# A change to a kernel

A Trainium2 kernel in raw Bass for eight cores. Each change is traced through the code before it is run; then its result is given, and at the end why.

## The inputs

From the reference program:

~~~python
kernel_name = 'mk_prb_d1_jaxref_2048_d0d6b7'
def setup_inputs(seed: int = 0):
    np.random.seed(seed)
    _w = jnp.asarray
    def _L0_attn_setup():
        import jax, jax.numpy as jnp
        import numpy as np
        D_MODEL = 2048
        N_HEADS = 16
        N_KV = 4
        D_HEAD = D_MODEL // N_HEADS
        N_GROUPS = N_HEADS // N_KV
        THETA = 10000.0
        def bitlinear(x, W):
            sw = jnp.mean(jnp.abs(W)) + 1e-05
            Wq = jnp.clip(jnp.round(W / sw), -1.0, 1.0) * sw
            sx = 127.0 / jnp.clip(jnp.max(jnp.abs(x), axis=-1, keepdims=True), 1e-05, None)
            xq = jnp.clip(jnp.round(x * sx), -128.0, 127.0) / sx
            return jnp.einsum('bsd,od->bso', xq, Wq)
        def rope_tables(seq, d_head, dtype=jnp.float32):
            freqs = 1.0 / THETA ** (jnp.arange(0, d_head, 2, dtype=dtype) / d_head)
            t = jnp.arange(seq, dtype=dtype)
            ang = jnp.outer(t, freqs)
            return (jnp.cos(ang), jnp.sin(ang))
        def apply_rope(x, cos, sin):
            c = cos[None, None]
            s = sin[None, None]
            x1, x2 = jnp.split(x, 2, axis=-1)
            return jnp.concatenate([x1 * c - x2 * s, x2 * c + x1 * s], axis=-1)
        key = jax.random.key(seed)
        ks = jax.random.split(key, 5)
        return {'x': jax.random.normal(ks[0], (2, 2048, D_MODEL), jnp.float32), 'Wq': jax.random.normal(ks[1], (D_MODEL, D_MODEL), jnp.float32) * 0.02, 'Wk': jax.random.normal(ks[2], (N_KV * D_HEAD, D_MODEL), jnp.float32) * 0.02, 'Wv': jax.random.normal(ks[3], (N_KV * D_HEAD, D_MODEL), jnp.float32) * 0.02, 'Wo': jax.random.normal(ks[4], (D_MODEL, D_MODEL), jnp.float32) * 0.02}
    _L0_attn_in = _L0_attn_setup()
    def _L0_ffn_setup():
        import jax, jax.numpy as jnp
        import numpy as np
        HIDDEN = 2048
        INTER = 5632
        B, S = (2, 2048)
        def _ternary(key, shape):
            return jax.random.randint(key, shape, -1, 2).astype(jnp.float32)
        key = jax.random.key(seed)
        ks = jax.random.split(key, 7)
        x = jax.random.normal(ks[0], (B, S, HIDDEN), dtype=jnp.float32)
        gate_w = _ternary(ks[1], (INTER, HIDDEN))
        up_w = _ternary(ks[2], (INTER, HIDDEN))
        down_w = _ternary(ks[3], (HIDDEN, INTER))
        gate_s = jax.random.uniform(ks[4], (INTER,), minval=0.01, maxval=0.1, dtype=jnp.float32)
        up_s = jax.random.uniform(ks[5], (INTER,), minval=0.01, maxval=0.1, dtype=jnp.float32)
        down_s = jax.random.uniform(ks[6], (HIDDEN,), minval=0.01, maxval=0.1, dtype=jnp.float32)
        return {'x': x, 'gate_w': gate_w, 'up_w': up_w, 'down_w': down_w, 'gate_s': gate_s, 'up_s': up_s, 'down_s': down_s}
    _L0_ffn_in = _L0_ffn_setup()
    _d = {
        "L0_attn_x": _L0_attn_in["x"],
        "L0_attn_Wq": _L0_attn_in["Wq"],
        "L0_attn_Wk": _L0_attn_in["Wk"],
        "L0_attn_Wv": _L0_attn_in["Wv"],
        "L0_attn_Wo": _L0_attn_in["Wo"],
        "L0_ffn_gate_w": _L0_ffn_in["gate_w"],
        "L0_ffn_up_w": _L0_ffn_in["up_w"],
        "L0_ffn_down_w": _L0_ffn_in["down_w"],
        "L0_ffn_gate_s": _L0_ffn_in["gate_s"],
        "L0_ffn_up_s": _L0_ffn_in["up_s"],
        "L0_ffn_down_s": _L0_ffn_in["down_s"],
    }
    _x0 = _d["L0_attn_x"]
    _d["L0_attn_x"] = jax.random.normal(jax.random.fold_in(jax.random.key(seed), 1), (4, 4096, 2048), dtype=_x0.dtype)
    del _x0
    return _d
~~~

## The kernel

This version passes the check below. Parts that the changes do not touch are left out, as marked.

~~~python
import numpy as np
import ml_dtypes
import concourse.bass as bass
import concourse.mybir as mybir
from concourse.bass import broadcast_tensor_aps
from concourse.bass_utils import run_bass_kernel_spmd
from contextlib import ExitStack
F32 = mybir.dt.float32
BF16 = mybir.dt.bfloat16
AF = mybir.ActivationFunctionType
ALU = mybir.AluOpType
AX = mybir.AxisListType
B, S, D, NH, NKV, DH, IFF = 4, 4096, 2048, 16, 4, 128, 5632
TOWN = 2048
# ... lines 15 to 17 left out
NB = TOWN // 128
SCALE = float(np.float32(1.0) / np.float32(np.sqrt(np.float32(DH))))
C1 = 12582912.0
# ... lines 21 to 24 left out
class Chain:
    def __init__(self, eng, sem):
        self.eng, self.sem, self.n = eng, sem, 0
    def step(self, ins):
        ins.then_inc(self.sem, 1)
        self.n += 1
    def settle(self):
        if self.n:
            self.eng.wait_ge(self.sem, self.n)
def build_program():
# ... lines 35 to 53 left out
    tern = scratch("tern", [40, 128, D], BF16)
    xq_scr = scratch("xq_scr", [32, 128, D], BF16)
    q_scr = scratch("q_scr", [NB, 128, NH * 128], BF16)
    res_scr = scratch("res_scr", [NDT, 128, TOWN], F32)
    root = ExitStack()
    def sem(name):
        return root.enter_context(nc.semaphore(name))
    def sb(name, shape, dt, stack=None, side=None):
        return (stack or root).enter_context(nc.sbuf_tensor(name, shape, dt, side=side))
# ... lines 63 to 65 left out
    ident_f = sb("ident_f_s", [128, 128], F32)
# ... lines 67 to 71 left out
    ones = consts[:, 0:128]
# ... lines 73 to 114 left out
    for k, tl in enumerate(list(range(8)) + list(range(16, 32))):
# ... lines 116 to 129 left out
    s_const = sem("s_const")
    def phase_ffn():
        st = ExitStack()
        s_x = [sem(f"f_x{i}") for i in range(8)]
        s_w = [sem(f"f_w{i}") for i in range(8)]
        s_grp, s_sg, s_hd, s_dev = sem("f_grp"), sem("f_sg"), sem("f_hd"), sem("f_dev")
        s_nb, s_xnb, s_tr, s_ev0, s_ev1 = (sem("f_nb"), sem("f_xnb"), sem("f_tr"), sem("f_ev0"),
                                           sem("f_ev1"))
        s_bl = [sem("f_bl0"), sem("f_bl1")]
        s_bs = [sem("f_bs0"), sem("f_bs1")]
        s_red, s_xn, s_sx, s_u, s_q = sem("f_red"), sem("f_xn"), sem("f_sx"), sem("f_u"), sem("f_q")
        s_acc, s_pm, s_sw, s_v = sem("f_acc"), sem("f_pm"), sem("f_sw"), sem("f_v")
        s_var, s_std = sem("f_var"), sem("f_std")
        s_xT = [sem("f_xT0"), sem("f_xT1")]
        s_rs = [sem("f_rs0"), sem("f_rs1")]
        with st:
# ... lines 146 to 148 left out
            ring = [sb(f"f_ring{i}", [128, 16, 128], BF16, st) for i in range(8)]
# ... lines 150 to 160 left out
            mx = sb("f_mx", [128, 1], F32, st)
# ... lines 162 to 170 left out
            with nc.Block() as block:
                @block.gpsimd
                def _(e):
                    for n, (half, m, i, j) in enumerate(pieces):
# ... lines 175 to 187 left out
                        e.dma_start(out=dst, in_=src).then_inc(s_w[n % 8], 16)
                @block.sync
                def _(e):
# ... lines 191 to 211 left out
                    def bg_store(s):
                        kind, k = task_at[s]
                        q = tq_no[s]
                        e.wait_ge(s_q, q + 1)
# ... lines 216 to 250 left out
                def _(t):
                    def transposes(k):
                        t.wait_ge(s_xnb, k + 1)
                        for g in range(2):
                            if k:
                                t.wait_ge((s_ev0, s_ev1)[g], k)
                            for j in range(8):
                                tr = t.transpose(ptr[g][:, j * 128:(j + 1) * 128],
                                                 xnb[k % 2][:, (g * 8 + j) * 128:(g * 8 + j + 1) * 128],
                                                 ident_bf[:])
                            tr.then_inc(s_tr, 1)
                    def have(piece):
                        n = pidx[piece]
                        t.wait_ge(s_w[n % 8], 16 * (n // 8 + 1))
# ... lines 265 to 268 left out
                    for half in range(2):
                        for e, (i, tc) in enumerate(entries[half]):
                            E = half * NE + e
# ... lines 272 to 281 left out
                            for dt in range(NDT):
                                mm = t.matmul(pg[E % 2][:], wt[:, dt, :],
                                              xnT[:, dt, tc * 512:(tc + 1) * 512],
                                              start=(dt == 0), stop=(dt == NDT - 1))
                            mm.then_inc(s_grp, 1)
# ... lines 287 to 291 left out
                            for dt in range(NDT):
                                mm = t.matmul(pu[E % 2][:], wt[:, dt, :],
                                              xnT[:, dt, tc * 512:(tc + 1) * 512],
                                              start=(dt == 0), stop=(dt == NDT - 1))
                            mm.then_inc(s_grp, 1)
# ... lines 297 to 302 left out
                        for h in range(NDT):
                            s = half * (NIT + NDT) + NIT + h
                            n = half * NDT + h
                            for j in range(3):
                                wt = have((half, "d", h, j))
                                for tc in range(2):
# ... lines 309 to 316 left out
                                    for it in range(last):
                                        mm = t.matmul(dbank(h, tc)[:], wt[:, it, :],
# ... lines 319 to 321 left out
                                    mm.then_inc(s_grp, 1)
# ... lines 323 to 325 left out
                def _(a):
# ... lines 327 to 332 left out
                    def norm(k):
                        a.wait_ge(s_nb, k + 1)
                        if k >= 2:
                            a.wait_ge(s_tr, 2 * (k - 1))
                        a.activation(xnb[k % 2][:], x0[:, k * D:(k + 1) * D], AF.Identity,
                                     bias=nb[:, k:k + 1], scale=rstd[:, k:k + 1]).then_inc(s_xnb, 1)
                    def evac(k):
                        a.wait_ge(s_tr, 2 * k + 2)
                        c = k % 8
                        a.activation(xnT[:, 8:16, c * 128:(c + 1) * 128],
                                     ptr[1][:].rearrange("p (a b) -> p a b", b=128),
                                     AF.Identity).then_inc(s_ev1, 1)
                    def silu(half, e):
                        E = half * NE + e
# ... lines 347 to 352 left out
                    def bg(s):
# ... lines 354 to 359 left out
                        if kind == "T":
                            a.wait_ge(s_sx, kind_no[s] + 1)
                            if is_norm(s):
                                kk = s - 36
                                a.wait_ge(s_tr, 2 * (kk - 1))
# ... lines 365 to 368 left out
                        else:
                            a.wait_ge(s_sw, 1)
                            a.wait_ge(s_bl[n % 2], 16 * (n // 2 + 1))
                            if q:
                                a.wait_ge(s_q, q)
# ... lines 374 to 404 left out
                def _(v):
# ... lines 406 to 426 left out
                    def evac(k):
                        v.wait_ge(s_tr, 2 * k + 1)
                        c = k % 8
                        v.tensor_copy(xnT[:, 0:8, c * 128:(c + 1) * 128],
                                      ptr[0][:].rearrange("p (a b) -> p a b", b=128)
                                      ).then_inc(s_ev0, 1)
                    def gate_up(half, e):
                        E = half * NE + e
# ... lines 435 to 440 left out
                    def down(half, h):
                        n = half * NDT + h
                        v.wait_ge(s_xT[n % 2], 16 * (n // 2 + 1))
                        for tc in range(2):
                            v.wait_ge(s_grp, after_d[(half, h, tc)])
                            sl = slice(tc * 512, (tc + 1) * 512)
                            v.scalar_tensor_tensor(xTt[n % 2][:, sl], dbank(h, tc)[:],
                                                   c_ds[:, h:h + 1], xTt[n % 2][:, sl],
                                                   ALU.mult, ALU.add).then_inc(s_dev, 1)
# ... lines 450 to 462 left out
                    def bg_second(s):
# ... lines 464 to 470 left out
                        v.tensor_scalar(xnf[:], xw[load_no[s] % 2][:], mv[m % 2][:, 0:1], r,
                                        ALU.subtract, ALU.mult).then_inc(s_xn, 1)
# ... lines 473 to 480 left out
                    def bg_last(s):
# ... lines 482 to 487 left out
                        if task_at[s][0] == "T":
                            v.tensor_scalar(xqb[q % 2][:], xnf[:], C1, None, ALU.subtract
                                            ).then_inc(s_q, 1)
                        else:
# ... lines 492 to 494 left out
                            v.tensor_scalar(xqb[q % 2][:], xqb[q % 2][:], 1.0, None, ALU.min
                                            ).then_inc(s_q, 1)
                    def weight_sums():
# ... lines 498 to 501 left out
                        v.tensor_scalar(acc[:], acc[:], 1.0, None, ALU.mult).then_inc(s_acc, 1)
# ... lines 503 to 519 left out
                    for half in range(2):
                        for e in range(NE):
# ... lines 522 to 534 left out
                            if half == 0 and e < 4:
# ... lines 536 to 538 left out
                                evac(4 + e)
# ... lines 540 to 542 left out
                        for h in range(NDT):
# ... lines 544 to 549 left out
                            if is_norm(s - 1):
                                evac(s - 1 - 36)
# ... lines 552 to 554 left out
    kT = sb("kT", [128, NKV, S], BF16, kv_stack, side="right")
    vaug = sb("vaug", [128, 32, NKV, VW], BF16, kv_stack, side="right")
    def phase_kvq():
        groups, pieces2, base, pend = [], [], {}, []
        for c in range(8):
            base[c] = len(pieces2)
            pieces2 += list(range(24 if c < 4 else 8))
# ... lines 562 to 564 left out
        gidx = {g: n for n, g in enumerate(groups)}
        for c in range(8):
# ... lines 567 to 572 stand in the diff
        s_w = [sem(f"k_w{i}") for i in range(8)]
        s_xq = [sem(f"k_xq{i}") for i in range(4)]
        s_cs, s_tr, s_ev, s_mm, s_rp, s_va, s_ad = (sem("k_cs"), sem("k_tr"), sem("k_ev"),
                                                    sem("k_mm"), sem("k_rp"), sem("k_va"),
                                                    sem("k_ad"))
        s_dg, s_bc, s_tab, s_sc, s_v = (sem("k_dg"), sem("k_bc"), sem("k_tab"), sem("k_sc"),
                                        sem("k_v"))
        s_one, s_f = sem("k_one"), sem("k_f")
        s_qs = [sem("k_qs0"), sem("k_qs1")]
        with st:
            ring = [sb(f"k_ring{i}", [128, 16, 128], BF16, st) for i in range(8)]
            xqT = [sb(f"k_xqT{i}", [128, NDT, 512], BF16, st) for i in range(2)]
            xqt = [sb(f"k_xqt{i}", [128, D], BF16, st) for i in range(4)]
# ... lines 586 to 589 left out
            qst = [sb(f"k_qst{i}", [128, 4, NH, 128], BF16, st) for i in range(2)]
            dg = sb("k_dg", [128, 512], F32, st)
# ... lines 592 to 594 left out
            pbc = ps("k_bc", [128, 512], F32, st)
            pgr = [ps(f"k_pg{i}", [128, 512], F32, st) for i in range(5)]
# ... lines 597 to 624 stand in the diff
                    e.wait_ge(s_qs[1], 32)
                @block.tensor
                def _(t):
                    def transposes(T):
                        tl, g = T // 2, T % 2
                        t.wait_ge(s_xq[tl % 4], 16 * (tl // 4 + 1))
                        if T >= 2:
                            t.wait_ge(s_ev, T - 1)
                        for j in range(8):
                            tr = t.transpose(ptr[g][:, j * 128:(j + 1) * 128],
                                             xqt[tl % 4][:, (g * 8 + j) * 128:(g * 8 + j + 1) * 128],
                                             ident_bf[:])
                        tr.then_inc(s_tr, 1)
                    def scale_rows(c):
                        t.wait_ge(s_dg, c + 1)
                        t.matmul(pbc[:], ones, dg[:], start=True, stop=True).then_inc(s_bc, 1)
                    for T in range(8):
                        transposes(T)
                    scale_rows(0)
                    for G, g in enumerate(groups):
                        m, c, h = g
                        pos = G - gidx[("k", c, 0)]
                        ng = 24 if c < 4 else 8
                        if pos == 0:
# ... lines 649 to 655 left out
                        if m == "v":
                            for j in range(4):
                                n = base[c] + 4 + j
                                if h == 0:
                                    t.wait_ge(s_w[n % 8], 16 * (n // 8 + 1))
                                wt = ring[n % 8][:].rearrange("p a b -> p (a b)")
                                for jj in range(4):
                                    mm = t.matmul(pgr[G % 5][:],
# ... lines 664 to 667 left out
                        else:
                            n = base[c] + (h if m == "k" else 8 + h)
                            t.wait_ge(s_w[n % 8], 16 * (n // 8 + 1))
                            for dt in range(NDT):
                                mm = t.matmul(pgr[G % 5][:], ring[n % 8][:, dt, :],
                                              xqT[c % 2][:, dt, :], start=(dt == 0),
                                              stop=(dt == NDT - 1))
                        mm.then_inc(s_mm, 1)
# ... lines 676 to 683 stand in the diff
                        tl, g = T // 2, T % 2
                        c = tl // 4
                        a.wait_ge(s_tr, T + 1)
                        a.activation(xqT[c % 2][:, g * 8:(g + 1) * 8,
                                                (tl % 4) * 128:(tl % 4 + 1) * 128],
                                     ptr[g][:].rearrange("p (a b) -> p a b", b=128),
                                     AF.Identity).then_inc(s_ev, 1)
                    a.activation(sqf[:], sqf[:], AF.Sqrt, scale=SCALE).then_inc(s_f, 1)
                    for T in range(8):
                        evac(T)
                    a.wait_ge(s_sc, 1)
                    for G, (m, c, h) in enumerate(groups):
                        pos = G - gidx[("k", c, 0)]
                        ng = 24 if c < 4 else 8
                        if m == "v":
                            tl = 4 * c + h
                            a.wait_ge(s_mm, G + 1)
# ... lines 701 to 708 stand in the diff
                    def diag(c):
                        if c:
                            v.wait_ge(s_bc, c)
                        for j in range(4):
                            i = v.tensor_scalar(dg[:, j * 128:(j + 1) * 128], ident_f[:],
                                                stokf[:, 4 * c + j:4 * c + j + 1], None, ALU.mult)
                        i.then_inc(s_dg, 1)
                    def tables(c):
                        v.wait_ge(s_cs, 16 * (c + 1))
                        v.wait_ge(s_bc, c + 1)
                        v.tensor_tensor(tab[c % 2][:, 0:512], csr[:, 0:512], pbc[:], ALU.mult)
                        v.tensor_tensor(tab[c % 2][:, 512:1024], csr[:, 512:1024], pbc[:],
                                        ALU.mult).then_inc(s_tab, 1)
                    v.wait_ge(s_f, 1)
                    ch.step(v.tensor_scalar(stokf[:], stok[:], sqf[:], None, ALU.mult))
                    v.tensor_scalar(stokv[:], stok[:], swt[:, 2:3], None, ALU.mult).then_inc(s_sc, 1)
# ... lines 725 to 727 left out
                    for G, g in enumerate(groups):
                        m, c, h = g
                        pos = G - gidx[("k", c, 0)]
                        if m != "v":
                            r = rope_no[g]
                            if pos == 0:
# ... lines 734 to 739 left out
                            v.tensor_tensor(rb[r % 2][0:64, :], pb[64:128, :], tb[64:128, 512:1024],
                                            ALU.mult)
                            v.tensor_tensor(rb[r % 2][64:128, :], pb[0:64, :], tb[0:64, 512:1024],
                                            ALU.mult).then_inc(s_rp, 1)
                        if c + 1 < 8:
                            if pos == 3:
                                diag(c + 1)
                            if pos == 5:
                                tables(c + 1)
                @block.gpsimd
                def _(e):
                    e.memset(vaug[:, :, :, DH:VW], 1.0).then_inc(s_one, 1)
                    e.dma_start(out=csr[:], in_=cs_in[0]).then_inc(s_cs, 16)
                    for g in groups:
# ... lines 754 to 764 left out
                        else:
                            if c >= 2 and h == 0:
                                e.wait_ge(s_qs[c % 2], 16)
                            e.tensor_tensor(qst[c % 2][:, :, h, :],
                                            ra[r % 2][:].rearrange("p (b q) -> p b q", q=128),
# ... lines 770 to 784 stand in the diff
            fill[at + 2] += [("bc", i, 0)]
# ... lines 786 to 792 stand in the diff
            fill[lo + k * (hi - lo) // (256 - keep)].append(("op", c, k))
        tail = [("op", c, k) for k in range(256 - keep, 256)] + tail
    tail += [("op", 3, k) for k in range(256)]
    bank_of, ord_of, nuse, held, prev = {}, {}, [0, 0], None, 1
    for it in [x for n in range(NP + 2) for x in fill[n]] + tail:
# ... lines 798 to 806 left out
        prev = bnk
        if kind == "op":
# ... lines 809 to 837 stand in the diff
            pv = [ps(f"a_pv{i}", [128, 512], F32, st) for i in range(2)]
            pm = [ps(f"a_pm{i}", [128, 512], F32, st) for i in range(2)]
            with nc.Block() as block:
# ... lines 841 to 850 stand in the diff
                        c, h = k // 16, k % 16
                        e.dma_start(out=res[k % 4][:], in_=res_scr[h, :, c * 512:(c + 1) * 512]
                                    ).then_inc(s_r[k % 4], 16)
                    def store(k):
                        c, h = k // 16, k % 16
# ... lines 856 to 868 stand in the diff
                    for i in range(4):
                        e.wait_ge(s_o[i], 16 * 16)
                @block.tensor
                def _(t):
                    def beside(it):
                        kind, c, k = it
                        use = ("op", c, k // 16) if kind == "op" else it
                        b = bank_of[use]
                        if kind != "op" or k % 16 == 0:
# ... lines 878 to 909 stand in the diff
                            t.wait_ge(s_msk, u + 1)
                        for hb in range(2):
                            if first and u:
                                t.wait_ge((s_c0, s_c1)[hb], u)
                            for half in range(2):
                                tile = tt + 16 * half
                                for g in (2 * hb, 2 * hb + 1):
                                    o = (g % 2) * VW
                                    mm = t.matmul(pv[hb][:, o:o + DH + 1],
                                                  pp[n % 4][:, half * 512 + g * 128:
                                                            half * 512 + (g + 1) * 128],
                                                  vaug[:, tile, kv, 0:DH + 1],
                                                  start=(first and half == 0 and g % 2 == 0),
                                                  stop=(last and half == 1 and g % 2 == 1),
                                                  skip_group_check=True)
                            if hb == 0 and last:
                                mm.then_inc(s_pv0, 1)
                        mm.then_inc(s_use, 1)
                    for n in range(NP + 2):
# ... lines 929 to 942 stand in the diff
                            beside(it)
                        if n >= 2:
                            attend(n - 2)
                    for it in tail:
# ... lines 947 to 960 stand in the diff
                @block.vector
                def _(v):
                    ch = Chain(v, s_v)
                    def evac(it):
                        kind, c, k = it
                        if kind == "op" and k % 16 != 15:
                            return
                        use = ("op", c, k // 16) if kind == "op" else it
                        b = bank_of[use]
                        if kind == "tr":
                            v.wait_ge(s_mp[b], mp_no[use])
                            v.tensor_copy(cqT[(c // 4) % 2][:, k * 8:(k + 1) * 8,
                                                           (c % 4) * 128:(c % 4 + 1) * 128],
                                          pm[b][:].bitcast(BF16)
                                          .rearrange("p (a b) -> p a b", b=128)).then_inc(s_me[b], 1)
                        elif kind == "bc":
                            v.wait_ge(s_mp[b], mp_no[use])
                            v.tensor_copy(bcs[(c // 4) % 2][:, (c % 4) * 128:(c % 4 + 1) * 128],
                                          pm[b][:, 0:128]).then_inc(s_me[b], 1)
                        else:
                            n = c * 16 + k // 16
                            v.wait_ge(s_og, n + 1)
# ... lines 983 to 995 stand in the diff
                                      pv[0][:, 0:2 * VW].rearrange("p (a b) -> p a b", b=VW)
                                      [:, :, 0:DH + 1]).then_inc(s_c0, 1)
# ... lines 998 to 1000 left out
                                      [:, :, 0:DH + 1]).then_inc(s_c1, 1)
# ... lines 1002 to 1021 stand in the diff
                                                    ALU.max, ALU.mult))
                            ch.settle()
                            ch.step(v.reciprocal(rsx[:, 2:3], rsx[:, 1:2]))
                            ch.step(v.tensor_tensor(rsx[:, 3:4], rsx[:, 1:2], swt[:, 3:4], ALU.mult))
                            ch.settle()
# ... lines 1027 to 1041 stand in the diff
                            for it in fill[n]:
# ... lines 1043 to 1052 stand in the diff
                            p4 = pp[n % 4][:].rearrange("p (a h q) -> p a h q", a=2, h=4)
                            a2, b2 = broadcast_tensor_aps(
                                p4, mask[:].rearrange("p a (o q) -> p a o q", o=1))
                            v.tensor_tensor(p4, a2, b2, ALU.mult).then_inc(s_msk, 1)
                    for it in tail:
                        evac(it)
# ... lines 1059 to 1084 left out
def kernel(L0_attn_x, L0_attn_Wq, L0_attn_Wk, L0_attn_Wv, L0_attn_Wo,
# ... lines 1086 to 1110 left out
    for core in range(8):
# ... lines 1112 to 1120 left out
        in_maps.append(dict(
# ... lines 1122 to 1126 left out
            ident_f=ident, consts=consts,
# ... lines 1128 to 1135 left out
~~~

## The check

Each version is built for the chip and then run in the instruction-level simulator with its race detector on. The run must end, and the outputs must be finite and agree with the reference within bounds. A version can fail by a data race, a semaphore race, a deadlock, NaN or inf, wrong values, a read of memory that it has not written, or a refusal by the build. The simulator fills memory that was never written with NaN and refuses most reads of bytes that still belong to an earlier tile.

## Change 1, to the kernel above

~~~diff
--- before.py
+++ after.py
@@ -567,6 +567,10 @@
             pend += [gidx[("k", c, h)] + 1 for h in range(4)] + [gidx[("v", c, 3)] + 1] * 4
             if c < 4:
                 pend += [gidx[("q", c, h)] + 1 for h in range(16)]
+        def turn(pos, ng):
+            first = max(0, ng - 9)
+            at = [first + max(0, k - (ng == 8)) for k in range(8)]
+            return [k for k in range(8) if at[k] == pos]
         rope_no = {g: n for n, g in enumerate(g for g in groups if g[0] != "v")}
         v_no = {g: n for n, g in enumerate(g for g in groups if g[0] == "v")}
         st = ExitStack()
@@ -597,28 +601,29 @@
             with nc.Block() as block:
                 @block.sync
                 def _(e):
-                    def xq_loads(c):
-                        for tl in range(4 * c, 4 * c + 4):
-                            if tl >= 4:
-                                e.wait_ge(s_tr, 2 * (tl - 3))
-                            e.dma_start(out=xqt[tl % 4][:], in_=xq_scr[tl]
-                                        ).then_inc(s_xq[tl % 4], 16)
+                    def xq_load(tl):
+                        if tl >= 4:
+                            e.wait_ge(s_tr, 2 * (tl - 3))
+                        e.dma_start(out=xqt[tl % 4][:], in_=xq_scr[tl]).then_inc(s_xq[tl % 4], 16)
                     def q_store(c):
                         e.wait_ge(s_ad, rope_no[("q", c, NH - 1)] + 1)
                         e.dma_start(out=q_scr[4 * c:4 * c + 4].rearrange("b p f -> p b f"),
                                     in_=qst[c % 2][:].rearrange("p b h q -> p b (h q)")
                                     ).then_inc(s_qs[c % 2], 16)
-                    xq_loads(0)
+                    for tl in range(4):
+                        xq_load(tl)
                     for c in range(8):
-                        for k in range(24 if c < 4 else 8):
+                        ng = 24 if c < 4 else 8
+                        for k in range(ng):
                             n = base[c] + k
                             if n >= 8:
                                 e.wait_ge(s_mm, pend[n - 8])
-                            tl = k if k < 8 else k
                             e.dma_start(out=ring[n % 8][:].rearrange("p a b -> p (a b)"),
-                                        in_=tern[tl]).then_inc(s_w[n % 8], 16)
-                        if c + 1 < 8:
-                            xq_loads(c + 1)
+                                        in_=tern[k]).then_inc(s_w[n % 8], 16)
+                            if c + 1 < 8:
+                                for j, at in enumerate((1, 3, 4, 4)):
+                                    if k == ng - 8 + at:
+                                        xq_load(4 * (c + 1) + j)
                         if 1 <= c <= 4:
                             q_store(c - 1)
                     e.wait_ge(s_qs[0], 32)
@@ -676,8 +681,8 @@
                         if c + 1 < 8:
                             if pos == 5:
                                 scale_rows(c + 1)
-                            if pos >= ng - 8:
-                                transposes(8 * (c + 1) + pos - (ng - 8))
+                            for T in turn(pos, ng):
+                                transposes(8 * (c + 1) + T)
                 @block.scalar
                 def _(a):
                     def evac(T):
@@ -701,8 +706,9 @@
                             a.activation(vaug[:, tl, :, 0:128],
                                          pgr[G % 5][:].rearrange("p (a b) -> p a b", b=128),
                                          AF.Identity, scale=stokv[:, tl:tl + 1]).then_inc(s_va, 1)
-                        if c + 1 < 8 and pos >= ng - 8:
-                            evac(8 * (c + 1) + pos - (ng - 8))
+                        if c + 1 < 8:
+                            for T in turn(pos, ng):
+                                evac(8 * (c + 1) + T)
                 @block.vector
                 def _(v):
                     ch = Chain(v, s_v)
@@ -770,15 +776,20 @@
                                             rb[r % 2][:].rearrange("p (b q) -> p b q", q=128),
                                             ALU.add).then_inc(s_ad, 1)
     phase_kvq()
-    pairs = [(i, kv, t) for i in range(NB) for kv in range(NKV) for t in range(i + 1)]
+    order = [3, 0, 2, 1] + list(range(4, NB))
+    units = [(i, kv) for two in ((3, 0), (2, 1)) for kv in range(NKV) for i in two]
+    units += [(i, kv) for i in range(4, NB) for kv in range(NKV)]
+    pos_of = {i: n for n, i in enumerate(order)}
+    unit_no = {u: n for n, u in enumerate(units)}
+    pairs = [(i, kv, t) for i, kv in units for t in range(i + 1)]
     NP = len(pairs)
     blk_first = [min(n for n, p in enumerate(pairs) if p[0] == i) for i in range(NB)]
     blk_last = [max(n for n, p in enumerate(pairs) if p[0] == i) for i in range(NB)]
     TR_LAG, OP_LAG = 10, 14
     fill = {n: [] for n in range(NP + 64)}
     tail = []
-    for i in range(NB):
-        at = blk_last[i] + TR_LAG
+    for i in order:
+        at = blk_last[i] + TR_LAG + 3 * (i in (0, 1))
         if at + 2 < NP + 2:
             fill[at] += [("tr", i, 0)]
             fill[at + 1] += [("tr", i, 1)]
@@ -786,7 +797,7 @@
         else:
             tail += [("tr", i, 0), ("tr", i, 1), ("bc", i, 0)]
     for c in range(3):
-        lo = blk_last[4 * c + 3] + OP_LAG
+        lo = max(blk_last[4 * c:4 * c + 4]) + OP_LAG + 3 * (c == 0)
         hi = blk_last[4 * c + 7] + (TR_LAG if c < 2 else 0)
         keep = 0 if c < 2 else 32
         for k in range(256 - keep):
@@ -809,29 +820,29 @@
             held = bnk
     def phase_attn():
         st = ExitStack()
-        s_q = [sem("a_q0"), sem("a_q1")]
+        s_q = [sem(f"a_q{i}") for i in range(4)]
         s_sc, s_exp, s_msk, s_pv0, s_use = (sem("a_sc"), sem("a_exp"), sem("a_msk"), sem("a_pv0"),
                                             sem("a_use"))
         s_c0, s_c1, s_v, s_cq, s_dg = sem("a_c0"), sem("a_c1"), sem("a_v"), sem("a_cq"), sem("a_dg")
         s_mp = [sem("a_mp0"), sem("a_mp1")]
         s_me = [sem("a_me0"), sem("a_me1")]
-        s_w = [sem(f"a_w{i}") for i in range(8)]
+        s_w = [sem(f"a_w{i}") for i in range(6)]
         s_r = [sem(f"a_r{i}") for i in range(4)]
         s_o = [sem(f"a_o{i}") for i in range(4)]
         s_og, s_ov, s_oa = sem("a_og"), sem("a_ov"), sem("a_oa")
         with st:
-            qb = [sb(f"a_q{i}", [128, NH * 128], BF16, st) for i in range(2)]
+            qb = [sb(f"a_q{i}", [128, NH * 128], BF16, st) for i in range(4)]
             pp = [sb(f"a_pp{i}", [128, 1024], BF16, st) for i in range(4)]
             pvs = [sb(f"a_pvs{i}", [128, 4, VW], F32, st) for i in range(2)]
             rs = sb("a_rs", [128, 4], F32, st)
-            ctx = [sb(f"a_ctx{i}", [128, D], F32, st) for i in range(2)]
-            mx = sb("a_mx", [128, 8], F32, st)
+            ctx = [sb(f"a_ctx{i}", [128, D], F32, st) for i in range(3)]
+            mx = sb("a_mx", [128, 12], F32, st)
             rsx = sb("a_rsx", [128, 4], F32, st)
             cq = [sb(f"a_cq{i}", [128, D], BF16, st) for i in range(2)]
             cqT = [sb(f"a_cqT{i}", [128, NDT, 512], BF16, st) for i in range(2)]
-            dg = sb("a_dg", [128, 128], F32, st)
+            dg = [sb(f"a_dg{i}", [128, 128], F32, st) for i in range(2)]
             bcs = [sb(f"a_bcs{i}", [128, 512], F32, st) for i in range(2)]
-            ring = [sb(f"a_ring{i}", [128, 16, 128], BF16, st) for i in range(8)]
+            ring = [sb(f"a_ring{i}", [128, 16, 128], BF16, st) for i in range(6)]
             res = [sb(f"a_res{i}", [128, 512], F32, st) for i in range(4)]
             ot = [sb(f"a_ot{i}", [128, 512], F32, st) for i in range(4)]
             psc = [ps(f"a_psc{i}", [128, 1024], F32, st) for i in range(2)]
@@ -841,10 +852,10 @@
                 @block.sync
                 def _(e):
                     def wo_load(k):
-                        if k >= 8:
-                            e.wait_ge(s_og, k - 7)
-                        e.dma_start(out=ring[k % 8][:].rearrange("p a b -> p (a b)"),
-                                    in_=tern[24 + k % 16]).then_inc(s_w[k % 8], 16)
+                        if k >= 6:
+                            e.wait_ge(s_og, k - 5)
+                        e.dma_start(out=ring[k % 6][:].rearrange("p a b -> p (a b)"),
+                                    in_=tern[24 + k % 16]).then_inc(s_w[k % 6], 16)
                     def res_load(k):
                         if k >= 4:
                             e.wait_ge(s_oa, k - 3)
@@ -856,13 +867,13 @@
                         e.wait_ge(s_oa, k + 1)
                         e.dma_start(out=outT[h, :, c * 512:(c + 1) * 512], in_=ot[k % 4][:]
                                     ).then_inc(s_o[k % 4], 16)
-                    for k in range(8):
+                    for k in range(6):
                         wo_load(k)
                         if k < 4:
                             res_load(k)
                     for k in range(64):
-                        if k + 8 < 64:
-                            wo_load(k + 8)
+                        if k + 6 < 64:
+                            wo_load(k + 6)
                         store(k)
                         if k + 4 < 64:
                             res_load(k + 4)
@@ -878,32 +889,32 @@
                             if ord_of[use]:
                                 t.wait_ge(s_me[b], ord_of[use])
                         if kind == "tr":
-                            t.wait_ge(s_cq, c + 1)
+                            t.wait_ge(s_cq, pos_of[c] + 1)
                             pt = pm[b][:].bitcast(BF16)
                             for j in range(8):
                                 mm = t.transpose(pt[:, j * 128:(j + 1) * 128],
-                                                 cq[c % 2][:, (k * 8 + j) * 128:(k * 8 + j + 1) * 128],
+                                                 cq[pos_of[c] % 2][:, (k * 8 + j) * 128:(k * 8 + j + 1) * 128],
                                                  ident_bf[:])
                             mm.then_inc(s_mp[b], 1)
                         elif kind == "bc":
-                            t.wait_ge(s_dg, c + 1)
-                            t.matmul(pm[b][:, 0:128], ones, dg[:], start=True,
+                            t.wait_ge(s_dg, pos_of[c] + 1)
+                            t.matmul(pm[b][:, 0:128], ones, dg[pos_of[c] % 2][:], start=True,
                                      stop=True).then_inc(s_mp[b], 1)
                         else:
                             h, dt = k // 16, k % 16
                             n = c * 16 + h
                             if dt == 0:
-                                t.wait_ge(s_w[n % 8], 16 * (n // 8 + 1))
+                                t.wait_ge(s_w[n % 6], 16 * (n // 6 + 1))
                                 if h == 0:
-                                    for u in [("tr", 4 * c + 3, 0), ("tr", 4 * c + 3, 1)]:
+                                    for u in [("tr", order[4 * c + 3], 0), ("tr", order[4 * c + 3], 1)]:
                                         t.wait_ge(s_me[bank_of[u]], ord_of[u] + 1)
-                            mm = t.matmul(pm[b][:], ring[n % 8][:, dt, :], cqT[c % 2][:, dt, :],
+                            mm = t.matmul(pm[b][:], ring[n % 6][:, dt, :], cqT[c % 2][:, dt, :],
                                           start=(dt == 0), stop=(dt == NDT - 1))
                             if dt == NDT - 1:
                                 mm.then_inc(s_og, 1)
                     def attend(n):
                         i, kv, tt = pairs[n]
-                        u = 4 * i + kv
+                        u = unit_no[(i, kv)]
                         first, last = tt == 0, tt == i
                         t.wait_ge(s_exp, n + 1)
                         if last:
@@ -929,14 +940,15 @@
                         if n < NP:
                             i, kv, tt = pairs[n]
                             if n == blk_first[i]:
-                                t.wait_ge(s_q[i % 2], 16 * (i // 2 + 1))
+                                p = pos_of[i]
+                                t.wait_ge(s_q[p % 4], 16 * (p // 4 + 1))
                             if n >= 2:
                                 t.wait_ge(s_exp, n - 1)
                             for half in range(2):
                                 kt = (tt + 16 * half) * 128
                                 mm = t.matmul(psc[n % 2][:, half * 512:(half + 1) * 512],
                                               kT[:, kv, kt:kt + 128],
-                                              qb[i % 2][:, kv * 512:(kv + 1) * 512],
+                                              qb[pos_of[i] % 4][:, kv * 512:(kv + 1) * 512],
                                               start=True, stop=True)
                             mm.then_inc(s_sc, 1)
                         for it in fill[n]:
@@ -947,14 +959,19 @@
                         beside(it)
                 @block.scalar
                 def _(a):
-                    def q_load(i):
-                        a.dma_start(out=qb[i % 2][:], in_=q_scr[i]).then_inc(s_q[i % 2], 16)
-                    q_load(0)
-                    q_load(1)
+                    def q_load(p):
+                        a.dma_start(out=qb[p % 4][:], in_=q_scr[order[p]]).then_inc(s_q[p % 4], 16)
+                    for p in range(4):
+                        q_load(p)
                     for n, (i, kv, tt) in enumerate(pairs):
                         a.wait_ge(s_sc, n + 1)
-                        if n == blk_first[i] and i >= 1 and i + 1 < NB:
-                            q_load(i + 1)
+                        if n == blk_first[i]:
+                            p = pos_of[i]
+                            if p == 2:
+                                q_load(4)
+                                q_load(5)
+                            if p >= 4 and p + 2 < NB:
+                                q_load(p + 2)
                         if n >= 4:
                             a.wait_ge(s_use, n - 3)
                         a.activation(pp[n % 4][:], psc[n % 2][:], AF.Exp).then_inc(s_exp, 1)
@@ -983,13 +1000,13 @@
                             if n >= 4:
                                 v.wait_ge(s_o[n % 4], 16 * (n // 4))
                             if k == 15:
-                                u = ("bc", 4 * c + 3, 0)
+                                u = ("bc", order[4 * c + 3], 0)
                                 v.wait_ge(s_me[bank_of[u]], ord_of[u] + 1)
                             v.tensor_tensor(ot[n % 4][:], pm[b][:], bcs[c % 2][:], ALU.mult
                                             ).then_inc(s_me[b], 1)
                     def unit_out(n):
                         i, kv, tt = pairs[n]
-                        u = 4 * i + kv
+                        u = unit_no[(i, kv)]
                         p = pvs[u % 2]
                         v.wait_ge(s_pv0, u + 1)
                         v.tensor_copy(p[:, 0:2, 0:DH + 1],
@@ -1002,20 +1019,21 @@
                         v.wait_ge(s_c1, u + 1)
                         ch.step(v.reciprocal(rs[:], p[:, :, DH]))
                         ch.settle()
-                        c_ = ctx[i % 2][:, kv * 512:(kv + 1) * 512]
+                        c_ = ctx[pos_of[i] % 3][:, kv * 512:(kv + 1) * 512]
                         a2, b2 = broadcast_tensor_aps(p[:, :, 0:DH],
                                                       rs[:].rearrange("p (h o) -> p h o", o=1))
                         ch.step(v.tensor_tensor(c_.rearrange("p (h d) -> p h d", d=DH), a2, b2,
                                                 ALU.mult))
                         ch.settle()
-                        m = (i % 2) * 4 + kv
+                        m = (pos_of[i] % 3) * 4 + kv
                         ch.step(v.tensor_reduce(mx[:, m:m + 1], c_, AX.X, ALU.max,
                                                 apply_absolute_value=True))
                     def quant(i, part):
-                        cb = ctx[i % 2]
+                        p = pos_of[i]
+                        cb = ctx[p % 3]
                         if part == 0:
                             ch.settle()
-                            m = (i % 2) * 4
+                            m = (p % 3) * 4
                             ch.step(v.tensor_reduce(rsx[:, 0:1], mx[:, m:m + 4], AX.X, ALU.max))
                             ch.settle()
                             ch.step(v.tensor_scalar(rsx[:, 1:2], rsx[:, 0:1], 1e-5, 1.0 / 127.0,
@@ -1027,15 +1045,15 @@
                             ch.step(v.tensor_scalar(cb[:], cb[:], rsx[:, 2:3], C1, ALU.mult, ALU.add))
                         else:
                             ch.settle()
-                            if i >= 2:
-                                u = ("tr", i - 2, 1)
+                            if p >= 2:
+                                u = ("tr", order[p - 2], 1)
                                 v.wait_ge(s_mp[bank_of[u]], mp_no[u])
-                            v.tensor_scalar(cq[i % 2][:], cb[:], C1, None, ALU.subtract
+                            v.tensor_scalar(cq[p % 2][:], cb[:], C1, None, ALU.subtract
                                             ).then_inc(s_cq, 1)
-                            if i:
-                                u = ("bc", i - 1, 0)
+                            if p >= 2:
+                                u = ("bc", order[p - 2], 0)
                                 v.wait_ge(s_mp[bank_of[u]], mp_no[u])
-                            v.tensor_scalar(dg[:], ident_f[:], rsx[:, 3:4], None, ALU.mult
+                            v.tensor_scalar(dg[p % 2][:], ident_f[:], rsx[:, 3:4], None, ALU.mult
                                             ).then_inc(s_dg, 1)
                     for n in range(NP + 2 + 4):
                         if n < NP + 2:
@@ -1043,10 +1061,11 @@
                                 evac(it)
                             if n >= 2 and pairs[n - 2][2] == pairs[n - 2][0]:
                                 unit_out(n - 2)
-                        for i in range(NB):
-                            if n == blk_last[i] + 3:
+                        for i in order:
+                            late = 3 * (i in (0, 1))
+                            if n == blk_last[i] + 3 + late:
                                 quant(i, 0)
-                            if n == blk_last[i] + 5:
+                            if n == blk_last[i] + 5 + late:
                                 quant(i, 1)
                         if n < NP and pairs[n][2] == pairs[n][0]:
                             v.wait_ge(s_exp, n + 1)
~~~

### Trace

1. The hunks in order.
 - kvq: `turn(pos, ng)` gives the group position of each of the eight transposes of the next chunk.
 - Sync: `xq_loads` becomes `xq_load(tl)`, issued inside the weight loop after k = ng-8+(1,3,4,4). It touches `xqt`, `s_xq`, `s_tr`.
 - Tensor and scalar: both use `turn`. This touches `ptr`, `xqT`, `s_tr`, `s_ev`.
 - Schedule: `order`, `units`, `pos_of`, `unit_no`, interleaved `pairs`, and 3 extra slots for blocks 0 and 1.
 - Attention buffers: `qb` 2→4, `ctx` 2→3, `mx` 8→12, `dg` 1→2, `ring` 8→6, with `s_q` and `s_w` to match.
 - Attention code: `wo_load`, `beside`, `attend`, `q_load`, `unit_out`, `quant` and the vector loop are re-indexed.

2. `turn` by hand. For ng=24, first=15 and `at` is 15..22. For ng=8, first=0 and `at` is 0,0,1,2,3,4,5,6. Each T appears once and in order, on both engines alike. Could the double at pos 0 overwrite `ptr`? `transposes(T)` waits `s_ev` >= T-1, so evac T-2 (same half g) is finished. For c=4, T=40 needs evac 38 and T=41 needs evac 39, both issued in chunk 3. The scalar pair waits `s_tr` 41 and 42. No `ptr` overwrite.

3. Is `xqT[(c+1)%2]` still read by chunk c-1 when evac writes it? Evac follows `s_tr` from a transpose queued behind every matmul of chunk c-1, and the Trainium skill's TensorE page says matmuls start and complete in program order. The waits at pos 0 of a chunk are in left-out lines; evacs for the next chunk end at pos 22 or 6, before that chunk starts.

4. Can the sync queue now block itself? `xq_load(tl)` waits `s_tr` >= 2(tl-3), exactly both halves of tile tl-4.
 - c=0: after k=17, whose ring wait is piece 9 (q1), tl=4 needs `s_tr` 2, from the opening transposes. Piece 12 already waits on v3, so v3 precedes q4; q1, q3 and q4 therefore fall before pos 15, where T=8 needs the tile.
 - c=4: k=1 waits on chunk 3's q9, then tl=20 needs 34 (T=32,33 at pos 15,16 of chunk 3). After k=4, tl=23 needs 40, chunk 3 pos 22.
 - c=6: after k=4 (chunk 5's v3), tl=31 needs 56, T=55 at chunk 5 pos 6.
 Each load for chunk c+1 waits only on chunk c-1, or for c<4 on early groups of chunk c. No cycle. `q_store` keeps its place, and `tern[k]` equals the old `tern[tl]`.

5. The pair order. Block 3 takes 4 pairs and block 0 one per kv: n=0..19, last 18 and 19. Blocks 2 and 1 take 20..39, last 37 and 39. Block 4 is 40..59, block 7 ends at 143, and NP=544. Units stay contiguous, and `unit_no` counts them in issue order, so `s_msk`, `s_pv0`, `s_c0`, `s_c1` and `pvs[u % 2]` count as the engines step.

6. Query loads. Initial loads p=0..3 fill `qb[0..3]`. At n=20 (p=2) scalar has waited `s_sc` 21, so QK 0..19 are done; `q_load(4)` and `q_load(5)` overwrite blocks 3 and 0, last read at 18 and 19. At n=40 (p=4), `q_load(6)` overwrites block 2, last read at 37; p=5 then loads 7 over block 1, last read at 39. p=13 loads 15. Tensor waits `16 * (p // 4 + 1)` on `s_q[p % 4]`; every earlier load on that semaphore was awaited before the next was issued. `q_scr` stores are complete: sync ends kvq on `s_qs[1]` 32 and its twin.

7. `ctx` and `mx`. Quant times: block 3 at 21 and 23; block 0 at 25 and 27; block 2 at 40 and 42; block 1 at 45 and 47; block 4 at 62 and 64. Does block 1, slot 0, overwrite block 3? Its first unit ends at pair 24, so `unit_out` runs at n=26, after 23. Block 4, slot 1, first writes at 46, after 27. Block 5, slot 2, starts after 60. Last units land at n=20, 21, 39 and 41, before quant part 0 of their blocks. `mx` offsets 0, 4, 8 follow the same slots, and `rsx` part 0/part 1 windows never interleave. The vector program order with the engine's own completion waits (`v.wait_ge(s_c1, u + 1)` and `ch.settle()`) covers the reuse.

8. `cq` and `dg`. Fill: block 3 at 28,29,30; block 0 at 32..34; block 2 at 47..49; block 1 at 52..54. Each block's first `tr` slot is five after its quant part 1. `s_cq` and `s_dg` rise in `order`, matching `pos_of[c] + 1`. Quant p=2 at n=42 awaits the transposes of block 3 (29) and its bc (30); p=3 at 47 awaits 33 and 34; p=4 at 64 awaits 48 and 49. All lie at earlier tensor iterations, so there is no cycle, and both two-deep buffers are guarded before overwriting.

9. Output projection. Chunk 0 starts at lo=39+14+3=56, after block 1's bc at 54, and ends at slot 152. Its start waits on the evacuations of `order[3]`=1; vector evacuates in fill order, so blocks 3, 0 and 2 are included. `cqT` columns use the real block number, so 384 holds block 3. The k==15 wait uses `order[4 * c + 3]`, the last bc. Block 8's write to `cqT[0]` at 189 follows chunk 0's matmuls. Bank assignment is partly left out, but it is driven by the same fill list.

10. Weight ring of 6. `wo_load(6)` waits `s_og` 1, so group 0 is done; `wo_load(63)` waits 58, so group 57 (slot 3) is done. Tensor waits `16 * (n // 6 + 1)` on the matching slot. The sync loop asks `s_og` k+1 before `store(k)`, which asks `s_oa` k+1. It closes.

11. Space. Attention: `qb` 16384, `pp` 8192, `ctx` 24576, `cq` 8192, `cqT` 32768, `dg` 1024, `bcs` 4096, `ring` 24576, `res` 8192, `ot` 8192: 136192. `kT` is 32768. With VW near 130, `vaug` is about 33280 and `pvs` 4160, so about 206500 with the small tiles. The Trainium skill's SBUF page gives about 208 KiB, 212992 bytes. Some 6500 remain for constants, whose sizes are left out; 512 for `ident_f` and a few similar tiles fit. The change adds 8192+8192+512+16-8192=8720. PSUM is untouched and semaphores net to zero.

12. Deadlock through short units: attend(4), block 0, waits `s_c0` 1 from `unit_out(3)` at vector n=5, which needs attend(3) at tensor n=5 and the mask of n=3. Tensor reaches attend(4) at n=6. Satisfied.

13. No fault emerged. The riskiest new access is block 1's writing of `ctx[0]` while block 3 is being quantised, closed by `late` and the n=23 versus n=26 order on vector. The residue is unseen constants in the space total and the unseen bank assignment. The forecast is a pass.

Verdict before the run: it passes the check (chance of passing: 86 in 100).

### Result

The version passed the check. It also gave the right result on a Trainium2 chip.

## Why change 1 passed

A near version deadlocked:

~~~text
DeadlockException: Deadlock detected!
simulate(): machine quiescent with 5 timeline(s) still parked — deadlock:
  Core 0: PE waits for DVE, DVE waits for PE.
  Core 0: PE is stuck at I-18534 (EventSemaphore, just before kernel.py:929): a_msk (Sem179) is 10 and must be >= 11. DVE I-28202 (TensorTensor, kernel.py:1075) would add 1, but comes 3 instructions after I-28199, where DVE is stuck; 53 more instructions would add to it.
  Core 0: DVE is stuck at I-28199 (EventSemaphore, just before kernel.py:1056): a_mp0 (Sem187) is 1 and must be >= 2. PE I-18548 (Matmult, kernel.py:901) would add 1, but comes 14 instructions after I-18534, where PE is stuck; 19 more instructions would add to it.
[cut]
~~~

From that version to this one (the hunks that bear on the fault; 6 others are left out):

~~~diff
--- before.py
+++ after.py
@@ -836,12 +836,12 @@
             pvs = [sb(f"a_pvs{i}", [128, 4, VW], F32, st) for i in range(2)]
             rs = sb("a_rs", [128, 4], F32, st)
-            ctx = [sb(f"a_ctx{i}", [128, D], F32, st) for i in range(2)]
-            mx = sb("a_mx", [128, 8], F32, st)
+            ctx = [sb(f"a_ctx{i}", [128, D], F32, st) for i in range(3)]
+            mx = sb("a_mx", [128, 12], F32, st)
             rsx = sb("a_rsx", [128, 4], F32, st)
             cq = [sb(f"a_cq{i}", [128, D], BF16, st) for i in range(2)]
             cqT = [sb(f"a_cqT{i}", [128, NDT, 512], BF16, st) for i in range(2)]
-            dg = sb("a_dg", [128, 128], F32, st)
+            dg = [sb(f"a_dg{i}", [128, 128], F32, st) for i in range(2)]
             bcs = [sb(f"a_bcs{i}", [128, 512], F32, st) for i in range(2)]
-            ring = [sb(f"a_ring{i}", [128, 16, 128], BF16, st) for i in range(8)]
+            ring = [sb(f"a_ring{i}", [128, 16, 128], BF16, st) for i in range(6)]
             res = [sb(f"a_res{i}", [128, 512], F32, st) for i in range(4)]
             ot = [sb(f"a_ot{i}", [128, 512], F32, st) for i in range(4)]
@@ -899,5 +899,5 @@
                         elif kind == "bc":
                             t.wait_ge(s_dg, pos_of[c] + 1)
-                            t.matmul(pm[b][:, 0:128], ones, dg[:], start=True,
+                            t.matmul(pm[b][:, 0:128], ones, dg[pos_of[c] % 2][:], start=True,
                                      stop=True).then_inc(s_mp[b], 1)
                         else:
@@ -968,5 +968,5 @@
                         if n == blk_first[i]:
                             p = pos_of[i]
-                            if p == 4:
+                            if p == 2:
                                 q_load(4)
                                 q_load(5)
@@ -1051,8 +1051,8 @@
                             v.tensor_scalar(cq[p % 2][:], cb[:], C1, None, ALU.subtract
                                             ).then_inc(s_cq, 1)
-                            if p:
-                                u = ("bc", order[p - 1], 0)
+                            if p >= 2:
+                                u = ("bc", order[p - 2], 0)
                                 v.wait_ge(s_mp[bank_of[u]], mp_no[u])
-                            v.tensor_scalar(dg[:], ident_f[:], rsx[:, 3:4], None, ALU.mult
+                            v.tensor_scalar(dg[p % 2][:], ident_f[:], rsx[:, 3:4], None, ALU.mult
                                             ).then_inc(s_dg, 1)
                     for n in range(NP + 2 + 4):
~~~

The easiest break was the diagonal tile feeding the `bc` matmul, now that blocks 3 and 0 end one pair apart. Vector queues `quant(0, 1)` at n=27, ahead of pair 27's mask. Tensor queues block 3's `bc` at iteration 30, but pair 27 closes a unit, so `attend(27)` in iteration 29 first needs `t.wait_ge(s_msk, u + 1)`, 11 for unit 10.

The near version had one `dg`; `if p:` made block 0 wait there for block 3's `bc`. The message shows both ends: DVE I-28199 wants `a_mp0` 2, PE I-18534 wants `a_msk` 11, and the releasing I-18548 and I-28202 each stand behind the blocked wait.

Two `dg` tiles and `if p >= 2:` remove it: block 0 waits for nothing, and block 2, at 42, waits for the `bc` of 30. The original kernel held the same one-deep wait safely: natural order put `quant(1, 1)` at 16, after `bc` 0 at 15.

The rule, from code and message: an engine must not wait for work another engine queues behind a wait on its own later instruction. The near version's `if p == 4:` would likely have hung later: block 4's query load sat behind that block's own `s_sc` wait (not run).

The trace in hindsight. Step 8 decided it: it gives the `bc` slots and finds two-deep `dg` waits met at 30, 34 and 49, before the quants at 42, 47 and 64. Step 6 closes the early query load.

Step 13 is false in "closed by `late`": `late` is 3 only for blocks 0 and 1, while 23 is block 3's quant (18+5) and 26 the `unit_out` of pair 24; neither contains it. Vector program order closes that access, together with the engine's own waits between the two (`v.wait_ge(s_c1, u + 1)` and `ch.settle()` in `unit_out`).

Steps 3, 4, 9 and 11 rested on left-out lines: the pos 0 waits, the group order, the bank assignment and the constants' sizes. The build settles the space; the simulator run shows no failure from the other three, and the chip gave right results.

To carry over. When blocks are reordered so that two finish almost together, compare each reuse wait's queue slot with the slot where the other engine releases it, and check whether that engine must first pass a wait on a later instruction of the waiting engine.
